# A change to a kernel

A Trainium2 kernel in raw Bass. Each change is traced through the code before it is run; then its result is given, and at the end why.

## The inputs

From the reference program:

~~~python
kernel_name = 'mk_prb_d1_jaxref_r8_52eec8'
~~~

The reference program's inputs, by name, type and shape:

~~~text
L0_attn_x: float32 [8, 1024, 128]
L0_attn_W_qkv: float32 [128, 384]
L0_attn_W_o: float32 [128, 128]
L0_ffn_centroids: float32 [8, 128]
L0_ffn_ln_g: float32 [8, 128]
L0_ffn_ln_b: float32 [8, 128]
L0_ffn_w1: float32 [8, 512, 128]
L0_ffn_b1: float32 [8, 512]
L0_ffn_w2: float32 [8, 128, 512]
L0_ffn_b2: float32 [8, 128]
~~~

## The kernel

This version passes the check below. Parts that the changes do not touch are left out, as marked.

~~~python
import concourse.bass as bass
from concourse import mybir
from contextlib import ExitStack
F32, BF16 = mybir.dt.float32, mybir.dt.bfloat16
I32, U32 = mybir.dt.int32, mybir.dt.uint32
ALU = mybir.AluOpType
ACT = mybir.ActivationFunctionType
AX = mybir.AxisListType.X
def reach(eng, sem, value):
    if value > 0:
        eng.wait_ge(sem, value)
def moe_attention_kernel(nc, x, w_qkv, w_o, centroids, ln_g, ln_b, w1, b1, w2, b2, out):
    B, L, D = x.shape
    E, F, _ = w1.shape
    P = 128
    H = 16
    DK = D // H
    NCH = L // P
    NT = B * NCH
    NTOK = B * L
    HALF = B // 2
    NQ = NT // HALF
    G = 4
    J = H // G
# ... lines 25 to 31 left out
    BATCH = G * HALF
    NB = NT // BATCH
    CH = 64
    NC = P // CH
    PAIRS = J // 2
    LATE = 9
    RT = 72
    assert RT >= NTOK // P + 1
    PAIR = 2
    NH = NT // PAIR
    ROUTED = LATE * HALF // PAIR
# ... lines 43 to 53 left out
    with ctx:
# ... lines 55 to 58 left out
        S = {}
        def s(name):
            if name not in S:
                S[name] = sem(name)
            return S[name]
# ... lines 64 to 79 left out
        ident = sb("ident", [P, P])
# ... lines 81 to 111 left out
        GW = 64
        state = sb("state", [P, B, GW])
        smid = sb("smid", [P, HALF, GW])
        dstate = sb("dstate", [P, NC, HALF, GW])
# ... lines 116 to 119 left out
        affT = sb("affT", [P, HALF * P])
        aff = sb("aff", [P, NT, E])
        rt1 = sb("rt1", [P, BATCH, E])
        rank = sb("rank", [P, BATCH, E])
        scan = sb("scan", [P, 2, BATCH, E], BF16)
        total = sb("total", [P, NT, E], BF16)
# ... lines 126 to 130 left out
        onesb = sb("onesb", [P, P], BF16)
# ... lines 132 to 135 left out
        cnt_i = sb("cnt_i", [P, E], I32)
        before = sb("before", [P, E, E])
# ... lines 138 to 158 left out
        BANK = 512
        sc = ctx.enter_context(nc.psum_tensor("sc", [P, G * BANK], F32))
# ... lines 161 to 167 stand in the diff
                           ap=[[2 * NC * HALF * G * PAIRS * SW, CH], [PAIRS * SW, HALF * G], [SW + DK, PAIRS], [1, DK]])
        def values_of(up, c):
            return vp[CH * c:CH * (c + 1), :].rearrange("p (q j d) -> p q j d", j=J, d=DK)[:, :, 2 * up:2 * up + 2, :]
        def by_act(h):
            return 1 if h < ROUTED else 0
        def inner(k):
            return SC[2 + k % 2] if k else FA
        def out_early(n):
            return n % 2 == 1 and n < 9
        block = ctx.enter_context(nc.Block())
        def expert_registers(eng):
            return [eng.alloc_register(f"expert{j}") for j in range(RING + 4)]
        def load_experts(eng, regs, i):
            eng.load(regs, eid_i[0:1, RING * i:RING * i + RING + 4])
            return [eng.snap(r, min_val=0, max_val=E - 1) for r in regs]
        @block.sync
        def _(sp):
# ... lines 185 to 204 left out
            def fill_tails():
# ... lines 206 to 208 left out
                regs = [sp.alloc_register(f"tail{e}") for e in range(E)]
# ... lines 210 to 227 left out
            def store_quad(n):
                c, half = n // 2, n % 2
                sp.wait_ge(s("res_ready"), n + 1)
# ... lines 231 to 256 left out
            sp.wait_ge(s("eid_ready"), 1)
            sp.wait_ge(s("tails"), 16 * (E + 1))
            for a in range(2):
                sp.wait_ge(s(f"scattered{a}"), 16 * NT // 2)
# ... lines 261 to 268 left out
        def _(pool):
            pool.memset(ident[:, :], 0.0).then_inc(s("pool_c"), 1)
# ... lines 271 to 299 left out
            pool.wait_ge(s("vz_zero1"), NC)
            sent = [0]
            def ln_norm(st, tiles):
# ... lines 303 to 309 left out
            def values_own(n):
                pool.wait_ge(s("v_sb"), n + 1)
                reach(pool, s("av_ps"), 2 * (n - 1))
# ... lines 313 to 318 stand in the diff
                pool.tensor_copy(own_columns(1, n % 2, 1), values_of(1, 1)).then_inc(s("vz_own"), 1)
                pool.wait_ge(s("vz_own"), n + 1)
            def mask_scores(h):
                pool.wait_ge(s("se_sb"), h + 1)
                pv = pr[:, h % 2, 0, :].rearrange("p (j t) -> p j t", t=CH)
                pool.tensor_tensor(pv, pv, bcast(causal[:, :], 1, PAIR * TW // CH), ALU.mult).then_inc(s("pr_even"), 1)
            def send_rows(count):
                for t in range(sent[0], min(NT, sent[0] + count)):
                    if t % BATCH == 0:
                        pool.wait_ge(s("route_done"), t // BATCH + 1)
                        pool.wait_ge(s("rows_done"), t // BATCH + 1)
# ... lines 330 to 333 left out
            def state_middle(n):
                half = n % 2
                pool.wait_ge(s("dsta_sb"), n + 1)
                reach(pool, s("inter_ps"), n)
                if n < 2:
                    pool.tensor_copy(smid[:, :, :], dstate[:, 0, :, :]).then_inc(s("smid_ready"), 1)
                else:
                    pool.tensor_tensor(smid[:, :, :], state[:, half * HALF:(half + 1) * HALF, :], dstate[:, 0, :, :],
                                       ALU.add).then_inc(s("smid_ready"), 1)
            def state_end(n):
                half = n % 2
                pool.wait_ge(s("dstb_sb"), n + 1)
                pool.wait_ge(s("smid_ready"), n + 1)
                reach(pool, s("intera_ps"), n - 1)
# ... lines 348 to 391 stand in the diff
            def scatter_out(k):
                a = k % DEEP
                pool.wait_ge(s("ye_ready"), k + 1)
                pool.indirect_dma_start(out_rows,
                                        bass.IndirectOffsetOnAxis(ap=xs[:, a, D + 2:D + 3].bitcast(U32), axis=0),
                                        ye[:, a, :], None, bounds_check=NTOK - 1, oob_is_err=False,
                                        compute_op=ALU.add).then_inc(s(f"out_done{a}"), 16)
# ... lines 399 to 401 left out
        def _(act):
            def ln_root(st):
# ... lines 404 to 409 left out
            def ln_norm(st, tiles):
# ... lines 411 to 417 left out
            def xT_copy(u, bank):
                act.wait_ge(s("xT_ps"), u + 1)
                nc.scalar.activation(xT[:, HALF * u:HALF * (u + 1), :],
                                     bank[:, :].rearrange("p (i t) -> p i t", t=P), ACT.Copy).then_inc(s("xT_sb"), 1)
            def affT_copy(b):
                act.wait_ge(s("affT_ps"), b + 1)
                reach(act, s("aff_ps"), b)
                nc.scalar.activation(affT[:, :], Y[0][:, :], ACT.Copy).then_inc(s("affT_sb"), 1)
            def q_expand(n, j):
                if j == 0:
                    act.wait_ge(s("q_ps"), n + 1)
# ... lines 429 to 433 left out
            def q_copy(n):
                reach(act, s("inter_ps"), n - 1)
                nc.scalar.activation(qT[:, n % 2, :], FA[:, :], ACT.Copy).then_inc(s("qT_sb"), 1)
            def k_square(n):
                act.wait_ge(s("kn_sb"), n + 1)
                reach(act, s("kvar_ready"), n)
                nc.scalar.activation(sq[:, :], kn[:, n % 2, :], ACT.Square).then_inc(s("sq_ready"), 1)
            def k_root(n):
                act.wait_ge(s("kvar_ready"), n + 1)
                reach(act, s("krs_ready"), n)
                nc.scalar.activation(kstd[:, :], kvar[:, :], ACT.Sqrt, scale=1.0 / DK, bias=eps[:, 0:1])\
                    .then_inc(s("kstd_ready"), 1)
            def second_root(b):
                act.wait_ge(s("var2_ready"), b + 1)
                tiles = slice(b * BATCH, (b + 1) * BATCH)
                nc.scalar.activation(tmp_nt2[:, tiles], tmp_nt[:, tiles], ACT.Sqrt, bias=eps[:, 0:1])\
                    .then_inc(s("std2_ready"), 1)
            def score_copy(h):
                act.wait_ge(s("sc_ps"), h + 1)
                reach(act, s("av_ps"), h - 1)
                nc.scalar.activation(pr[:, h % 2, 0, :], SC[0], ACT.Copy).then_inc(s("se_sb"), 1)
            def values_own(n):
                act.wait_ge(s("v_sb"), n + 1)
                reach(act, s("av_ps"), 2 * (n - 1))
                nc.scalar.activation(own_columns(0, n % 2, 0), values_of(0, 0), ACT.Copy)
                nc.scalar.activation(own_columns(1, n % 2, 1), values_of(1, 1), ACT.Copy).then_inc(s("vz_own"), 1)
            def values_across(n):
                act.wait_ge(s("v_sb"), n + 1)
                if n < 2:
                    act.wait_ge(s(f"vz_zero{n}"), NC)
# ... lines 464 to 466 left out
            def small_copy():
                act.wait_ge(s("small_ps"), 1)
                nc.scalar.activation(smallT[:, 0:NSM], Y[1][:, 0:NSM], ACT.Copy).then_inc(s("small_sb"), 1)
            def kT_copy(n):
                act.wait_ge(s("kT_ps"), n + 1)
                reach(act, s("sc_ps"), 2 * (n - 1))
                nc.scalar.activation(kT[:, n % 2, :], FB[:, :], ACT.Copy).then_inc(s("kT_sb"), 1)
            def kn_copy(n):
                act.wait_ge(s("kn_ps"), n + 1)
                reach(act, s("ds_ps"), n - 1)
# ... lines 477 to 482 stand in the diff
            nc.scalar.activation(junk[:, :], eps[:, :], ACT.Sqrt)
            ln_root(0)
            ln_norm(0, (0, 1))
            ln_root(1)
# ... lines 487 to 489 left out
            for j in range(J):
                q_expand(0, j)
            k_square(0)
            xT_copy(1, Y[0])
            k_root(0)
# ... lines 495 to 541 stand in the diff
                of = SC[k % 2][:, 0:P] if k > 1 else FB[:, k * P:(k + 1) * P]
                nc.scalar.activation(xsT[:, k % 2, :], of, ACT.Identity, scale=gT[:, bass.ds(e, 1)],
# ... lines 544 to 559 left out
            act.wait_ge(s("eid_ready"), 1)
            regs = expert_registers(act)
# ... lines 562 to 580 left out
        def _(dve):
            chain = [0]
            def link(ins):
                chain[0] += 1
                ins.then_inc(s("dve_chain"), 1)
                dve.wait_ge(s("dve_chain"), chain[0])
# ... lines 587 to 597 left out
            nc.vector.memset(smallT[:, NSM:2 * 32], 0.0).then_inc(s("small_sb"), 1)
# ... lines 599 to 601 left out
            def ln_stats(st, tiles):
# ... lines 603 to 608 left out
            def ln_moments(st):
# ... lines 610 to 614 left out
            def ln_inverse(st):
                c, lo, hi = STEPS[st]
                dve.wait_ge(s("std_ready"), st + 1)
                nc.vector.reciprocal(rstd[:, c * B + lo:c * B + hi], std[:, c % 2, lo:hi]).then_inc(s("rstd_ready"), 1)
                dve.wait_ge(s("rstd_ready"), st + 1)
            def ln_shift(st):
                c, lo, hi = STEPS[st]
                nc.vector.scalar_tensor_tensor(out=nmr[:, c * B + lo:c * B + hi], in0=mv[:, c * B + lo:c * B + hi, 0],
                                               scalar=-1.0, in1=rstd[:, c * B + lo:c * B + hi], op0=ALU.mult,
                                               op1=ALU.mult).then_inc(s("nmr_ready"), 1)
            def ln_norm(st, tiles):
# ... lines 626 to 634 left out
            nc.vector.tensor_reduce(out=gmask[:, :], in_=headmask[:, :].rearrange("p (g k) -> p k g", g=G), axis=AX,
                                    op=ALU.add).then_inc(s("masks_ready"), 1)
# ... lines 637 to 651 left out
            def kT_copy(n):
                dve.wait_ge(s("kT_ps"), n + 1)
                reach(dve, s("sc_ps"), 2 * (n - 1))
                nc.vector.tensor_copy(kT[:, n % 2, :], FB[:, :]).then_inc(s("kT_sb"), 1)
            def kn_copy(n):
                dve.wait_ge(s("kn_ps"), n + 1)
                reach(dve, s("ds_ps"), n - 1)
                nc.vector.tensor_copy(kn[:, n % 2, :], FB[:, :]).then_inc(s("kn_sb"), 1)
            def k_var(n):
                dve.wait_ge(s("sq_ready"), n + 1)
                nc.vector.tensor_reduce(out=kvar[:, :], in_=sq[:, :].rearrange("p (h d) -> p h d", d=DK), axis=AX,
                                        op=ALU.add).then_inc(s("kvar_ready"), 1)
            def k_rstd(n):
                dve.wait_ge(s("kstd_ready"), n + 1)
                nc.vector.reciprocal(krs[:, :], kstd[:, :]).then_inc(s("krs_ready"), 1)
            def v_scale(n, bank):
                dve.wait_ge(s("v_ps"), n + 1)
# ... lines 669 to 672 left out
                nc.vector.tensor_tensor(vp[:, :].rearrange("p (q d) -> p q d", d=DK),
                                        bank[:, :].rearrange("p (q d) -> p q d", d=DK), bcast(krs[:, :], 2, DK),
                                        ALU.mult).then_inc(s("v_sb"), 1)
            def score_mask(h):
                dve.wait_ge(s("sc_ps"), h + 1)
                reach(dve, s("av_ps"), h - 1)
                a = by_act(h)
                for b in range(PAIR if h == NH - 1 else 1):
                    w = slice(b * TW, (b + 1) * TW) if h == NH - 1 else slice(0, PAIR * TW)
                    j = (w.stop - w.start) // CH
                    nc.vector.tensor_tensor(pr[:, h % 2, a:G, w].rearrange("p g (j t) -> p g j t", t=CH),
                                            sc[:, a * BANK:G * BANK].rearrange("p (g w) -> p g w", w=BANK)[:, :, w]
                                            .rearrange("p g (j t) -> p g j t", t=CH),
                                            bcast(bcast(causal[:, :], 1, j), 1, G - a), ALU.mult).then_inc(s("so_sb"), 1)
# ... lines 687 to 693 stand in the diff
                nc.vector.tensor_tensor(dstate[:, 1, :, :], FA[:, 0:HALF * GW].rearrange("p (i k) -> p i k", k=GW),
                                        bcast(smask[:, :], 1, HALF), ALU.mult).then_inc(s("dstb_sb"), 1)
            def state_steps(n):
                st = state[:, (n % 2) * HALF:(n % 2 + 1) * HALF, :]
                dve.wait_ge(s("dsta_sb"), n + 1)
                reach(dve, s("inter_ps"), n)
                nc.vector.tensor_tensor(smid[:, :, :], st, dstate[:, 0, :, :], ALU.add).then_inc(s("smid_ready"), 1)
                if n < NQ - 2:
# ... lines 702 to 704 left out
                    nc.vector.tensor_tensor(st, smid[:, :, :], dstate[:, 1, :, :], ALU.add).then_inc(s("state_ready"), 1)
            def result(n):
                half = n % 2
                dve.wait_ge(s("out_ps"), n + 1)
                dve.wait_ge(s(f"resid_in{half}"), 16 * (n // 2 + 1))
                nc.vector.tensor_tensor(res[:, half, :, :], Y[n % 2][:, :].rearrange("p (i d) -> p i d", d=D),
                                        res[:, half, :, :], ALU.add).then_inc(s("res_ready"), 1)
            def w_transpose(e):
                dve.wait_ge(s(f"w_in{e % RAW}"), 32 * G * (e // RAW + 1))
                dve.wait_ge(s("v_ps"), 2 * e + 2)
                nc.vector.transpose(w1T_blocks(e), w1raw[:, e % RAW, :, :])
                nc.vector.transpose(w2T_blocks(e), w2raw[:, e % RAW, :, :].rearrange("p j (c a) -> p j c a", a=SQ))\
                    .then_inc(s("wts_ready"), 1)
            def over_e(v):
                return bcast(v, 2, E)
            def over_t(v, n=NT):
                return bcast(v, 1, n)
# ... lines 722 to 728 stand in the diff
                dve.wait_ge(s("aff_sb"), b + 1)
                link(nc.vector.tensor_reduce(out=rows[:, tiles, D + 1], in_=aff[:, tiles, :], axis=AX, op=ALU.max))
                link(nc.vector.tensor_tensor(rt1[:, :, :], aff[:, tiles, :], over_e(rows[:, tiles, D + 1]), ALU.is_ge))
                link(nc.vector.tensor_tensor(rt1[:, :, :], rt1[:, :, :], over_t(desc[:, :], BATCH), ALU.mult))
                link(nc.vector.tensor_reduce(out=top[:, tiles], in_=rt1[:, :, :], axis=AX, op=ALU.max))
                link(nc.vector.tensor_tensor(ohb[:, tiles, :], rt1[:, :, :], over_e(top[:, tiles]), ALU.is_equal))
            def count(b):
# ... lines 736 to 738 left out
                while step < BATCH:
# ... lines 740 to 742 left out
                    ins = nc.vector.tensor_tensor(nxt[:, step:BATCH, :], cur[:, step:BATCH, :],
# ... lines 744 to 754 left out
            def second_norm(b):
                tiles = slice(b * BATCH, (b + 1) * BATCH)
                link(nc.vector.tensor_tensor(tmp_nt[:, tiles], rstd[:, tiles], rstd[:, tiles], ALU.mult))
                nc.vector.tensor_tensor(tmp_nt[:, tiles], tmp_nt[:, tiles], mv[:, tiles, 1], ALU.mult)\
                    .then_inc(s("var2_ready"), 1)
            def second_rstd(b):
                tiles = slice(b * BATCH, (b + 1) * BATCH)
                dve.wait_ge(s("std2_ready"), b + 1)
                nc.vector.reciprocal(rows[:, tiles, D], tmp_nt2[:, tiles]).then_inc(s("rows_done"), 1)
# ... lines 764 to 771 stand in the diff
                dve.wait_ge(s("rank_sb"), b + 1)
                link(nc.vector.tensor_reduce(out=top[:, tiles], in_=rank[:, :, :], axis=AX, op=ALU.add))
                nc.vector.tensor_copy(pos_i[:, tiles], top[:, tiles]).then_inc(s("route_done"), 1)
            def tiles_of_experts():
                nc.vector.scalar_tensor_tensor(out=tail_i[:, :], in0=cnt_i[:, :], scalar=float(1 - P), in1=tail0_i[:, :],
                                               op0=ALU.add, op1=ALU.add).then_inc(s("tail_ready"), 1)
# ... lines 778 to 783 left out
            def slots_begun():
                link(nc.vector.tensor_scalar(cnt[:, 0, :], cnt[:, 0, :], -1.0, float(RT), ALU.mult, ALU.add))
                link(nc.vector.tensor_tensor(eidf, over_t(cnt[:, 1, :], NS), bcast(iotk[:, :], 2, E), ALU.is_le))
            def experts_of_slots():
                link(nc.vector.tensor_reduce(out=place[:, 0:NS], in_=eidf, axis=AX, op=ALU.add))
                link(nc.vector.tensor_scalar(eid_i[:, 2:NS + 2], place[:, 0:NS], float(E - 1), None, ALU.min))
            def places_of_slots():
                link(nc.vector.tensor_tensor(eidf, eidf, over_t(cnt[:, 0, :], NS), ALU.mult))
            def slots_placed():
                link(nc.vector.tensor_reduce(out=place[:, 0:NS], in_=eidf, axis=AX, op=ALU.add))
                link(nc.vector.tensor_tensor(place[:, 0:NS], place[:, 0:NS], iotk[:, :], ALU.add))
                nc.vector.tensor_scalar(place_i[:, 0:NS], place[:, 0:NS], float(E * RT), None, ALU.min)\
                    .then_inc(s("eid_ready"), 1)
            def se_scale(k):
# ... lines 798 to 802 left out
            def se_weights(k, e):
                reach(dve, s("d_ps"), k - 2)
                nc.vector.tensor_copy(ws[:, k % 3, :], wts[:, bass.ds(e * WE, WE)]).then_inc(s("ws_ready"), 1)
            def se_shift(k, e):
# ... lines 807 to 809 left out
                nc.vector.scalar_tensor_tensor(out=yb[:, k % 2, :], in0=b2b[:, e, :], scalar=xs[:, a, D + 1:D + 2],
                                               in1=xs[:, a, 0:D], op0=ALU.mult, op1=ALU.add).then_inc(s("yb_ready"), 1)
            def se_result(k):
# ... lines 813 to 816 left out
                nc.vector.scalar_tensor_tensor(out=ye[:, a, :], in0=banks[k % 2][:, 0:D],
                                               scalar=xs[:, a, D + 1:D + 2], in1=yb[:, k % 2, :], op0=ALU.mult,
                                               op1=ALU.add).then_inc(s("ye_ready"), 1)
# ... lines 820 to 823 left out
            k_var(0)
            ln_moments(2)
            k_rstd(0)
            v_scale(0, Y[1])
# ... lines 828 to 906 stand in the diff
            dve.wait_ge(s("b2_in"), 16)
            for i in range(ROUNDS):
                if i:
                    e = load_experts(dve, regs, i)
# ... lines 911 to 921 left out
        def _(pe):
            mm = nc.tensor.matmul
# ... lines 924 to 928 left out
            def small_transpose():
                pe.wait_ge(s("small_in"), 16 * (FC + 3))
                nc.tensor.transpose(Y[1][:, 0:NSM], small[:, :], ident[0:NSM, 0:NSM]).then_inc(s("small_ps"), 1)
            def x_transpose(u, bank):
# ... lines 933 to 940 left out
            def affinities(b):
                n = 2 * b + 1
                pe.wait_ge(s("res_ready"), n)
                pe.wait_ge(s("xT_sb"), HALF * (b + 1))
                pe.wait_ge(s("small_sb"), 2)
                for g in range(G):
                    u = G * b + g
                    last = mm(Y[0][32 * g:32 * (g + 1), :], cenT, xT[:, HALF * u:HALF * (u + 1), :]
                              .rearrange("p i t -> p (i t)"), start=True, stop=True)
# ... lines 950 to 974 stand in the diff
            def k_transpose(n):
                pe.wait_ge(s("kT_sb"), n + 1)
                for i in range(HALF):
                    last = nc.tensor.transpose(FB[:, i * D:(i + 1) * D], kT[:, n % 2, i * P:(i + 1) * P], ident[:, :])
                last.then_inc(s("kn_ps"), 1)
            def v_project(n, bank):
                if n:
                    pe.wait_ge(s("kn_sb"), n + 1)
                for i in range(HALF):
                    last = mm(bank[:, i * D:(i + 1) * D], xT[:, HALF * n + i, :], wqkv[:, 2 * D:3 * D], start=True, stop=True)
                last.then_inc(s("v_ps"), 1)
# ... lines 986 to 1004 stand in the diff
                last.then_inc(s("ds_ps"), 1)
            def scores(h):
# ... lines 1007 to 1012 left out
                for b in range(PAIR):
                    i = h % 2 * PAIR + b
                    for c in range(NC):
                        tok = slice(i * P + CH * c, i * P + CH * (c + 1))
                        at = b * TW + c * PAIRS * CH
                        for up in range(2):
                            for g in range(G):
                                r = slice(SW * g, SW * (g + 1))
                                last = mm(SC[g][CH * up:CH * (up + 1), at:at + PAIRS * CH],
                                          kT[r, n % 2, tok], qx[r, n % 2, i, 2 * up:2 * up + 2, CH * c:CH * (c + 1)],
                                          start=True, stop=True)
# ... lines 1024 to 1035 stand in the diff
                        for a in range(P // GW):
                            r = slice(GW * a, GW * (a + 1))
                            last = mm(Y[half][r, i * P:i * P + CH], state[r, half * HALF + i, :],
                                      qT[r, half, i * P:i * P + CH], start=(i == 0), stop=False)
                    last.then_inc(s("intera_ps"), 1)
            def inter_second(n):
                half = n % 2
                pe.wait_ge(s("smid_ready"), n + 1)
                pe.wait_ge(s("qT_sb"), n + 1)
                for i in range(HALF):
# ... lines 1046 to 1058 stand in the diff
                pe.wait_ge(s("so_sb"), h + 1)
                for b in range(PAIR):
                    i = h % 2 * PAIR + b
                    if b and h == NH - 1:
                        pe.wait_ge(s("so_sb"), NH + 1)
                    for c in range(NC):
                        for p in range(PAIRS):
                            for g in range(G):
                                k = b * TW + (c * PAIRS + p) * CH
# ... lines 1068 to 1074 stand in the diff
                for i in range(HALF):
                    last = mm(Y[n % 2][:, i * D:(i + 1) * D], y[:, n % 2, i * P:(i + 1) * P], wo[:, :], start=True, stop=True)
                last.then_inc(s("out_ps"), 1)
# ... lines 1078 to 1090 stand in the diff
            pe.wait_ge(s("wqkv_in"), 16)
            pe.wait_ge(s("xT_sb"), 1)
            q_project(0)
            pe.wait_ge(s("wqkv_ready"), 1)
            kT_project(0)
            x_transpose(1, Y[0])
# ... lines 1097 to 1138 stand in the diff
                to = SC[k % 2][:, 0:P] if k > 1 else FB[:, k * P:(k + 1) * P]
                nc.tensor.transpose(to, xss[:, k % 2, :], ident[:, :]).then_inc(s("sex_ps"), 1)
# ... lines 1141 to 1148 left out
            def se_down(k):
                pe.wait_ge(s("ht_sb"), k + 1)
                reach(pe, s("ye_ready"), k - 1)
                for c in range(FC):
                    last = mm(banks[k % 2][:, 0:D], ht[:, k % 2, c * P:(c + 1) * P],
# ... lines 1154 to 1160 stand in the diff
            pe.wait_ge(s("qT_sb"), NQ)
            se_up(0)
            pe.wait_ge(s("se_sb"), ROUTED)
# ... lines 1164 to 1190 left out
~~~

## The check

Each version is built for the chip and then run in the instruction-level simulator with its race detector on. The run must end, and the outputs must be finite and agree with the reference within bounds. A version can fail by a data race, a semaphore race, a deadlock, NaN or inf, wrong values, a read of memory that it has not written, or a refusal by the build. The simulator fills memory that was never written with NaN and refuses most reads of bytes that still belong to an earlier tile.

## Change 1, to the kernel above

~~~diff
--- before.py
+++ after.py
@@ -161,7 +161,7 @@
         SC = [sc[:, g * BANK:(g + 1) * BANK] for g in range(G)]
         banks = [ctx.enter_context(nc.psum_tensor(f"bank{i}", [P, BANK], F32)) for i in range(4)]
         FA, FB, Y = banks[0], banks[1], banks[2:4]
-        RANK = HALF * GW
+        RANK = 0
         def own_columns(up, par, c):
             v = vz[CH * up:CH * (up + 1), par, c, 0, 0, 0, 2 * DK * up:2 * DK * up + DK]
             return bass.AP(tensor=vz, offset=v.offset,
@@ -313,6 +313,7 @@
                 if n == 0:
                     pool.wait_ge(s("vz_zero0"), NC)
                 reach(pool, s("pr_even"), min(2 * n, ROUTED))
+                reach(pool, s("state_ready"), n)
                 for a in range(2):
                     reach(pool, s(f"scattered{a}"), 16 * ((sent[0] + 1 - a) // 2))
                 pool.tensor_copy(own_columns(0, n % 2, 0), values_of(0, 0))
@@ -348,44 +349,26 @@
                 pool.tensor_tensor(state[:, half * HALF:(half + 1) * HALF, :], smid[:, :, :], dstate[:, 1, :, :],
                                    ALU.add).then_inc(s("state_ready"), 1)
             values_own(0)
-            for h in range(ROUTED):
-                n = h // 2
-                mask_scores(h)
-                if h % 2 == 0:
-                    state_middle(n)
-                    state_end(n)
-                    if n > 3:
-                        send_rows(1)
-                    if n + 1 < NCH:
-                        ln_norm(n + 2, range(4))
-                        ln_norm(n + 2, (4,))
-                    else:
-                        pool.wait_ge(s("q_ps"), n + 2)
-                        send_rows(1)
-                else:
-                    if n + 1 >= NCH:
-                        send_rows(1)
-                    if n + 1 < LATE:
-                        values_own(n + 1)
-                    if n >= 3:
-                        send_rows(2)
-            for h in range(ROUTED, NH):
-                n = h // 2
-                pool.wait_ge(s("sc_ps"), h + 1)
-                send_rows(1)
-                if h % 2 == 0:
-                    pool.wait_ge(s("av_ps"), h)
-                    send_rows(1)
-                    if n + 1 < NQ:
-                        pool.wait_ge(s("q_ps"), n + 2)
-                        send_rows(1)
-                elif n + 1 < NQ:
-                    pool.wait_ge(s("v_ps"), n + 2)
-                    send_rows(1)
-                    pool.wait_ge(s("inter_ps"), n + 1)
-                    send_rows(1)
-                    pool.wait_ge(s("out_ps"), n)
-                    send_rows(1)
+            for n in range(LATE):
+                norm = n + 1 < NCH
+                mask_scores(2 * n)
+                if n >= 3:
+                    send_rows(3 if norm else 3)
+                if norm:
+                    ln_norm(n + 2, range(4))
+                    ln_norm(n + 2, (4,))
+                mask_scores(2 * n + 1)
+                state_middle(n)
+                if not norm:
+                    send_rows(2)
+                state_end(n)
+                if n + 1 < LATE:
+                    values_own(n + 1)
+            for n in range(LATE, NQ - 1):
+                pool.wait_ge(s("av_ps"), 2 * n)
+                send_rows(4)
+                pool.wait_ge(s("sc_ps"), 2 * n + 2)
+                send_rows(3)
             assert sent[0] == NT
             for half in range(2):
                 pool.wait_ge(s(f"attn_out{half}"), 16 * NCH)
@@ -477,6 +460,7 @@
                 nc.scalar.activation(kn[:, n % 2, :], FB[:, :], ACT.Copy).then_inc(s("kn_sb"), 1)
             def y_copy(n):
                 act.wait_ge(s("av_ps"), 2 * n + 2)
+                act.wait_ge(s("inter_ps"), n + 1)
                 reach(act, s("out_ps"), n - 1)
                 nc.scalar.activation(y[:, n % 2, :], Y[n % 2][:, :], ACT.Copy).then_inc(s("y_sb"), 1)
             act.wait_ge(s("eps_ready"), 1)
@@ -495,47 +479,44 @@
             score_copy(0)
             q_copy(0)
             values_across(0)
-            for h in range(NH):
-                n = h // 2
+            ln_root(2)
+            for n in range(NQ):
                 more = n + 1 < NQ
                 norm = n + 1 < NCH
-                if h % 2 and more:
+                if n and by_act(2 * n):
+                    score_copy(2 * n)
+                if norm:
+                    ln_norm(n + 2, (5, 6))
+                if n:
+                    y_copy(n - 1)
+                if more:
+                    kT_copy(n + 1)
                     q_expand(n + 1, 0)
+                    kn_copy(n + 1)
+                    k_square(n + 1)
                     q_expand(n + 1, 1)
-                if h and by_act(h):
-                    score_copy(h)
-                if h % 2 == 0:
-                    if more:
-                        kT_copy(n + 1)
-                    if norm:
-                        ln_root(n + 2)
-                    if n:
-                        y_copy(n - 1)
-                    if more:
-                        kn_copy(n + 1)
-                        k_square(n + 1)
-                    if norm:
-                        ln_norm(n + 2, (5, 6))
-                    if n in (2, 4, 6, 8):
-                        second_root(n // 2 - 1)
-                else:
-                    if more:
-                        k_root(n + 1)
-                        for j in range(2, J):
-                            q_expand(n + 1, j)
-                    if n < 8 and n % 2 == 1:
-                        affT_copy(n // 2)
-                    if more:
-                        q_copy(n + 1)
-                    if more:
-                        values_across(n + 1)
-                    if norm:
-                        xT_copy(2 * n + 2, FA)
-                        xT_copy(2 * n + 3, FB)
-                    if more and n + 1 >= LATE:
-                        values_own(n + 1)
-                    if n == 0:
-                        small_copy()
+                if by_act(2 * n + 1):
+                    score_copy(2 * n + 1)
+                if more:
+                    k_root(n + 1)
+                    for j in range(2, J):
+                        q_expand(n + 1, j)
+                    q_copy(n + 1)
+                if n == 0:
+                    small_copy()
+                if n < 8 and n % 2 == 1:
+                    affT_copy(n // 2)
+                if n in (2, 4, 6, 8):
+                    second_root(n // 2 - 1)
+                if norm:
+                    xT_copy(2 * n + 2, FA)
+                    xT_copy(2 * n + 3, Y[(n + 1) % 2])
+                if more:
+                    values_across(n + 1)
+                if n + 2 < NCH:
+                    ln_root(n + 3)
+                if more and n + 1 >= LATE:
+                    values_own(n + 1)
             def se_xT(k, e):
                 act.wait_ge(s("sex_ps"), max(k + 1, 2))
                 reach(act, s("h_ps"), k - 1)
@@ -687,7 +668,8 @@
             def dstate_first(n):
                 dve.wait_ge(s("ds_ps"), n + 1)
                 reach(dve, s("smid_ready"), n)
-                nc.vector.tensor_tensor(dstate[:, 0, :, :], Y[n % 2][:, 0:HALF * GW].rearrange("p (i k) -> p i k", k=GW),
+                nc.vector.tensor_tensor(dstate[:, 0, :, :], (FB if n else Y[0])[:, 0:HALF * GW]
+                                        .rearrange("p (i k) -> p i k", k=GW),
                                         bcast(smask[:, :], 1, HALF), ALU.mult).then_inc(s("dsta_sb"), 1)
             def dstate_second(n):
                 reach(dve, s("state_ready"), n)
@@ -722,7 +704,7 @@
             def aff_copy(b):
                 dve.wait_ge(s("aff_ps"), b + 1)
                 nc.vector.tensor_copy(aff[:, b * BATCH:(b + 1) * BATCH, :].rearrange("p (g i) e -> p i g e", g=G),
-                                      Y[0][:, :].rearrange("p (i g r) -> p i g r", i=HALF, g=G)[:, :, :, 0:E])\
+                                      FB[:, :].rearrange("p (i g r) -> p i g r", i=HALF, g=G)[:, :, :, 0:E])\
                     .then_inc(s("aff_sb"), 1)
             def choose(b):
                 tiles = slice(b * BATCH, (b + 1) * BATCH)
@@ -764,8 +746,8 @@
             def ranks(b):
                 dve.wait_ge(s("rank_ps"), b + 1)
                 if b == NB - 1:
-                    link(nc.vector.tensor_scalar(cnt_i[:, :], FA[:, RANK + BATCH * E:RANK + BATCH * E + E], float(P - 1), None, ALU.add))
-                nc.vector.tensor_tensor(rank[:, :, :], FA[:, RANK:RANK + BATCH * E].rearrange("p (t e) -> p t e", e=E),
+                    link(nc.vector.tensor_scalar(cnt_i[:, :], FB[:, RANK + BATCH * E:RANK + BATCH * E + E], float(P - 1), None, ALU.add))
+                nc.vector.tensor_tensor(rank[:, :, :], FB[:, RANK:RANK + BATCH * E].rearrange("p (t e) -> p t e", e=E),
                                         ohb[:, b * BATCH:(b + 1) * BATCH, :], ALU.mult).then_inc(s("rank_sb"), 1)
             def places(b):
                 tiles = slice(b * BATCH, (b + 1) * BATCH)
@@ -828,79 +810,74 @@
             nc.vector.tensor_scalar(notbefore[:, :], ones_v[:, :], 1.0, None, ALU.subtract)
             nc.vector.tensor_copy(iotk[:, :], iot_i[:, :])
             nc.vector.tensor_copy(rows[:, :, D + 2].bitcast(I32), id_i[:, :])
-            for h in range(NH):
-                n = h // 2
+            for n in range(NQ):
                 more = n + 1 < NQ
                 norm = n + 1 < NCH
                 stat = n + 2 < NCH
-                if h % 2 == 0:
-                    if n == NQ - 1:
-                        dstate_first(n)
-                        score_mask(h)
-                    else:
-                        score_mask(h)
-                        dstate_first(n)
-                    if n < NQ - 2:
-                        dstate_second(n)
-                    if n in (3, 5, 7, 9):
-                        ranks(n // 2 - 1)
-                    if n >= LATE:
-                        state_steps(n)
-                    if norm:
-                        ln_inverse(n + 2)
-                        ln_shift(n + 2)
-                        ln_norm(n + 2, (7,))
-                    if stat:
-                        ln_stats(n + 3, range(4))
-                    if n in (2, 4, 6):
-                        second_norm(n // 2 - 1)
-                        choose(n // 2 - 1)
-                    if n in (3, 5, 7, 9):
-                        places(n // 2 - 1)
-                    if 7 <= n < 7 + E:
-                        w_transpose(n - 7)
-                    if n == LATE:
-                        tiles_of_experts()
-                    if n == LATE + 1:
-                        slots_begun()
-                    if n == LATE + 2:
-                        experts_of_slots()
-                    if n == LATE + 3:
-                        places_of_slots()
-                    if n == LATE + 4:
-                        slots_placed()
-                    if n and out_early(n):
-                        result(n - 1)
-                else:
-                    if more:
-                        k_var(n + 1)
-                    score_mask(h)
-                    if more:
-                        k_rstd(n + 1)
-                        v_scale(n + 1, FB)
-                    if n == NQ - 1:
-                        dve.wait_ge(s("wts_ready"), E)
-                        se_weights(0, e[2])
-                        se_weights(1, e[3])
-                        se_scale(0)
-                        se_scale(1)
-                    if n and not out_early(n):
-                        result(n - 1)
-                    if n == NQ - 2:
-                        regs = expert_registers(dve)
-                        dve.wait_ge(s("eid_ready"), 1)
-                        e = load_experts(dve, regs, 0)
-                    if n in (2, 4, 6, 8):
-                        count(n // 2 - 1)
-                        second_rstd(n // 2 - 1)
-                    if stat:
-                        ln_stats(n + 3, range(4, B))
-                        ln_moments(n + 3)
-                    if n < 8 and n % 2 == 1:
-                        aff_copy(n // 2)
-                    if n == 7:
-                        second_norm(NB - 1)
-                        choose(NB - 1)
+                early = n < 8
+                if norm:
+                    ln_inverse(n + 2)
+                    ln_shift(n + 2)
+                if n == 0:
+                    dstate_first(n)
+                score_mask(2 * n)
+                if n:
+                    dstate_first(n)
+                if n < NQ - 2:
+                    dstate_second(n)
+                if n in (3, 5, 7, 9):
+                    ranks(n // 2 - 1)
+                if n in (2, 4, 6, 8):
+                    aff_copy(n // 2 - 1)
+                if n >= LATE:
+                    state_steps(n)
+                if norm:
+                    ln_norm(n + 2, (7,))
+                if n in (3, 5, 7, 9):
+                    places(n // 2 - 1)
+                if stat:
+                    ln_stats(n + 3, range(4))
+                if n in (2, 4, 6, 8):
+                    second_norm(n // 2 - 1)
+                    choose(n // 2 - 1)
+                if 7 <= n < 7 + E:
+                    w_transpose(n - 7)
+                if n == LATE:
+                    tiles_of_experts()
+                if n == LATE + 1:
+                    slots_begun()
+                if n == LATE + 2:
+                    experts_of_slots()
+                if n == LATE + 3:
+                    places_of_slots()
+                if n == LATE + 4:
+                    slots_placed()
+                if more:
+                    k_var(n + 1)
+                if n and early:
+                    result(n - 1)
+                score_mask(2 * n + 1)
+                if more:
+                    k_rstd(n + 1)
+                    v_scale(n + 1, FB)
+                if n == NQ - 1:
+                    dve.wait_ge(s("wts_ready"), E)
+                    se_weights(0, e[2])
+                    se_weights(1, e[3])
+                    se_scale(0)
+                    se_scale(1)
+                if not early:
+                    result(n - 1)
+                if n == NQ - 2:
+                    regs = expert_registers(dve)
+                    dve.wait_ge(s("eid_ready"), 1)
+                    e = load_experts(dve, regs, 0)
+                if stat:
+                    ln_stats(n + 3, range(4, B))
+                    ln_moments(n + 3)
+                if n in (2, 4, 6, 8):
+                    count(n // 2 - 1)
+                    second_rstd(n // 2 - 1)
             se_scale(2)
             result(NQ - 1)
             dve.wait_ge(s("sc_ps"), NH)
@@ -950,25 +927,25 @@
                 last.then_inc(s("affT_ps"), 1)
             def affinities_back(b):
                 pe.wait_ge(s("affT_sb"), b + 1)
+                pe.wait_ge(s("dsta_sb"), 2 * b + 3)
                 for i in range(HALF):
-                    last = nc.tensor.transpose(Y[0][:, i * P:(i + 1) * P], affT[:, i * P:(i + 1) * P], ident[:, :])
+                    last = nc.tensor.transpose(FB[:, i * P:(i + 1) * P], affT[:, i * P:(i + 1) * P], ident[:, :])
                 last.then_inc(s("aff_ps"), 1)
-            def first_left(n):
-                pe.wait_ge(s("xT_sb") if n + 1 < NCH else s("qT_sb"), 2 * n + 3 if n + 1 < NCH else n + 2)
-            def second_left(n):
-                pe.wait_ge(s("xT_sb") if n + 1 < NCH else s("v_sb"), 2 * n + 4 if n + 1 < NCH else n + 2)
             def q_project(n):
                 if n:
                     pe.wait_ge(s("dstb_sb"), min(n, NQ - 2))
-                if n in (4, 6, 8, 10):
-                    pe.wait_ge(s("rank_sb"), n // 2 - 1)
+                    pe.wait_ge(s("qT_sb"), n)
                 mm(FA[:, :], wqkv[:, 0:D], xT[:, HALF * n:HALF * (n + 1), :].rearrange("p i t -> p (i t)"), start=True,
                    stop=True).then_inc(s("q_ps"), 1)
             def kT_project(n):
                 if n == 1:
                     pe.wait_ge(s("kn_sb"), 1)
                 elif n:
-                    second_left(n - 2)
+                    pe.wait_ge(s("dsta_sb"), n)
+                if n in (3, 5, 7, 9):
+                    pe.wait_ge(s("aff_sb"), n // 2)
+                if n in (4, 6, 8, 10):
+                    pe.wait_ge(s("rank_sb"), n // 2 - 1)
                 pe.wait_ge(s("xT_sb"), n + 1)
                 mm(FB[:, :], wqkv[:, D:2 * D], xT[:, HALF * n:HALF * (n + 1), :].rearrange("p i t -> p (i t)"), start=True,
                    stop=True).then_inc(s("kT_ps"), 1)
@@ -986,19 +963,14 @@
             def state_step(n):
                 pe.wait_ge(s("kn_sb"), n + 1)
                 pe.wait_ge(s("v_sb"), n + 1)
-                bank_y_free(n)
                 if n == 0:
-                    pe.wait_ge(s("qT_sb"), 1)
                     pe.wait_ge(s("xT_sb"), 2)
-                else:
-                    first_left(n - 1)
-                if n == 1:
-                    pe.wait_ge(s("small_sb"), 2)
-                if n in (3, 5, 7, 9):
-                    rank_tokens(n // 2 - 1)
+                elif n < NCH:
+                    pe.wait_ge(s("xT_sb"), 2 * n + 1)
+                pe.wait_ge(s("qT_sb"), n + 1)
                 for i in range(HALF):
                     for a in range(P // GW):
-                        for c, bank in ((0, Y[n % 2]), (1, FA))[:2 if n < NQ - 2 else 1]:
+                        for c, bank in ((0, FB if n else Y[0]), (1, FA))[:2 if n < NQ - 2 else 1]:
                             r, k = slice(CH * c, CH * (c + 1)), slice(i * D + GW * a, i * D + GW * (a + 1))
                             last = mm(bank[GW * a:GW * (a + 1), i * GW:(i + 1) * GW], kn[r, n % 2, k], vp[r, k], start=True,
                                       stop=True)
@@ -1024,12 +996,14 @@
                 last.then_inc(s("sc_ps"), 1)
             def bank_y_free(n):
                 reach(pe, s("res_ready"), n - 1)
-                if n % 2 == 0 and 2 <= n <= 8:
-                    pe.wait_ge(s("aff_sb"), n // 2)
+                if n < NCH:
+                    pe.wait_ge(s("xT_sb"), 2 * n + 2)
+                if n == 8:
+                    pe.wait_ge(s("affT_sb"), NB)
             def inter_first(n):
                 half = n % 2
                 if n >= 2:
-                    pe.wait_ge(s("dsta_sb"), n + 1)
+                    bank_y_free(n)
                     pe.wait_ge(s("state_ready"), n - 1)
                     pe.wait_ge(s("qT_sb"), n + 1)
                     for i in range(HALF):
@@ -1046,13 +1020,16 @@
                     for a in range(P // GW):
                         r = slice(GW * a, GW * (a + 1))
                         last = mm(Y[half][r, i * P + CH:(i + 1) * P], smid[r, i, :], qT[r, half, i * P + CH:(i + 1) * P],
-                                  start=False, stop=False)
+                                  start=False, stop=(i == HALF - 1 and n < NQ - 1))
                 last.then_inc(s("inter_ps"), 1)
             def products(h):
                 n = h // 2
                 half = n % 2
                 if h % 2 == 0:
-                    pe.wait_ge(s("dsta_sb"), n + 1)
+                    if n == 0:
+                        pe.wait_ge(s("dsta_sb"), 1)
+                    if n == 1:
+                        bank_y_free(1)
                     pe.wait_ge(s("vz_own"), n + 1)
                     pe.wait_ge(s("vz_across"), n + 1)
                 pe.wait_ge(s("pr_even"), min(h + 1, ROUTED))
@@ -1068,7 +1045,7 @@
                                 last = mm(Y[half][SW * g:SW * (g + 1), i * P + CH * c:i * P + CH * (c + 1)],
                                           vz[:, half, c, i, g, p, :], pr[:, h % 2, g, k:k + CH],
                                           start=(n < 2 and i == 0 and c == 0 and p == 0),
-                                          stop=(i == HALF - 1 and c == NC - 1 and p == PAIRS - 1))
+                                          stop=(h == NH - 1 and i == HALF - 1 and c == NC - 1 and p == PAIRS - 1))
                 last.then_inc(s("av_ps"), 1)
             def output(n):
                 pe.wait_ge(s("y_sb"), n + 1)
@@ -1078,13 +1055,14 @@
             def rank_tokens(b):
                 tiles = slice(b * BATCH, (b + 1) * BATCH)
                 pe.wait_ge(s("counted"), b + 1)
-                to = FA[:, RANK:RANK + BATCH * E]
+                pe.wait_ge(s("dsta_sb"), 2 * b + 4)
+                to = FB[:, RANK:RANK + BATCH * E]
                 mm(to, notbefore[:, :], ohb[:, tiles, :].rearrange("p t e -> p (t e)"), start=True, stop=False)
                 mm(to, onesb[:, :], total[:, tiles, :].rearrange("p t e -> p (t e)"), start=False, stop=False)
                 last = mm(to.rearrange("p (t e) -> p t e", e=E), onesb[:, :], bcast(base[:, :], 1, BATCH), start=False,
                           stop=True)
                 if b == NB - 1:
-                    last = mm(FA[:, RANK + BATCH * E:RANK + BATCH * E + E], onesb[:, :], total[:, NT - 1, :], start=True, stop=True)
+                    last = mm(FB[:, RANK + BATCH * E:RANK + BATCH * E + E], onesb[:, :], total[:, NT - 1, :], start=True, stop=True)
                 last.then_inc(s("rank_ps"), 1)
             x_transpose(0, SC[0])
             keep_busy(9)
@@ -1097,42 +1075,50 @@
             k_transpose(0)
             v_project(0, Y[1])
             pe.wait_ge(s("wo_in"), 16)
-            for h in range(NH):
-                n = h // 2
+            for n in range(NQ):
                 more = n + 1 < NQ
                 norm = n + 1 < NCH
-                scores(h)
-                if h % 2 == 0:
-                    if more:
-                        kT_project(n + 1)
+                early = n < 8
+                scores(2 * n)
+                if n:
+                    products(2 * n - 1)
                     state_step(n)
-                    if h:
-                        products(h - 1)
+                    inter_second(n - 1)
                     inter_first(n)
-                    if more:
-                        k_transpose(n + 1)
-                    if n and out_early(n):
-                        output(n - 1)
-                    if more:
-                        q_project(n + 1)
-                else:
-                    products(h - 1)
-                    if n < 8 and n % 2 == 1:
-                        affinities(n // 2)
-                    if more:
-                        v_project(n + 1, FB)
-                    inter_second(n)
-                    if n and not out_early(n):
-                        output(n - 1)
-                    if norm:
-                        pe.wait_ge(s("qT_sb"), n + 2)
-                        x_transpose(2 * n + 2, FA)
-                        pe.wait_ge(s("v_sb"), n + 2)
-                        x_transpose(2 * n + 3, FB)
-                    if n < 8 and n % 2 == 1:
-                        affinities_back(n // 2)
-                    if n == 0:
-                        small_transpose()
+                if n in (2, 4, 6, 8):
+                    affinities_back(n // 2 - 1)
+                if n in (3, 5, 7, 9):
+                    rank_tokens(n // 2 - 1)
+                if more:
+                    kT_project(n + 1)
+                if n == 0:
+                    state_step(0)
+                if more:
+                    q_project(n + 1)
+                    k_transpose(n + 1)
+                if n and early:
+                    output(n - 1)
+                if n == 0:
+                    small_transpose()
+                scores(2 * n + 1)
+                products(2 * n)
+                if n < 8 and n % 2 == 1:
+                    affinities(n // 2)
+                if more:
+                    v_project(n + 1, FB)
+                if not early:
+                    output(n - 1)
+                if norm:
+                    pe.wait_ge(s("qT_sb"), n + 2)
+                    x_transpose(2 * n + 2, FA)
+                    if n:
+                        pe.wait_ge(s("res_ready"), n)
+                        if n % 2:
+                            pe.wait_ge(s("affT_sb"), n // 2 + 1)
+                    else:
+                        pe.wait_ge(s("small_sb"), 2)
+                    x_transpose(2 * n + 3, Y[(n + 1) % 2])
+            inter_second(NQ - 1)
             def se_trans(k):
                 pe.wait_ge(s("xss_ready"), k + 1)
                 reach(pe, s("sex_sb"), k - 1)
@@ -1154,7 +1140,7 @@
                               ws[:, k % 3, F + c * D:F + (c + 1) * D], start=(c == 0), stop=(c == FC - 1))
                 last.then_inc(s("d_ps"), 1)
             products(NH - 1)
-            pe.wait_ge(s("v_sb"), NQ)
+            pe.wait_ge(s("dsta_sb"), NQ)
             se_trans(0)
             se_trans(1)
             output(NQ - 1)
~~~

### Trace

1. The diff, in order.
- `RANK = 0`: column base of the rank product.
- Pool `values_own`: one more wait, `state_ready`.
- Pool loop: `mask_scores`, `ln_norm`, `state_*`, `send_rows` reordered, with new row counts.
- ACT `y_copy`: extra wait on `inter_ps`. ACT loop: per n instead of per h, with `ln_root` one step ahead and the second x copy from `Y[(n+1)%2]`.
- DVE `dstate_first`, `aff_copy`, `ranks`: banks become FB (Y[0] for dstate at n=0). DVE loop is rebuilt.
- PE: `affinities_back`, `rank_tokens` and the first-chunk state product go to FB. Waits change in `q_project`, `kT_project`, `state_step`, `bank_y_free`, `inter_first`, `products`. Stop flags move; the loop is rebuilt; `inter_second(n-1)` runs in step n. The tail waits on `dsta_sb`.

2. Sizes. `affT_sb` reaching NB for odd n<8 gives NB=4. Names and ranges agree with B=8, HALF=4, BATCH=16, NT=64, NCH=8, NQ=16, NH=32, ROUTED=18.
Pool rows: n=3..8 send 3 each (18), n=7 and 8 send 2 more (22), n=9..14 send 7 each (42). The total is 64, so `assert sent[0] == NT` holds.

3. Bank FB at step n. It holds v(n) from the previous step, then `state_step(n)`, optionally affinities or rank, then kT(n+1), kn(n+1), v(n+1).
- `state_step` waits `v_sb` n+1, so `v_scale(n)` has read FB.
- `affinities_back(b)` at n=2b+2 waits `dsta_sb` 2b+3 = n+1; `rank_tokens(b)` at n=2b+3 waits 2b+4 = n+1. Both follow `dstate_first(n)`.
- `kT_project(m)`, m=n+1, waits `dsta_sb` m, plus `aff_sb` m//2 for m=3,5,7,9 (1 to 4) and `rank_sb` m//2-1 for m=4,6,8,10 (1 to 4). Each is exactly the batch just written.
- At m=1 the state product is not in FB, and `kn_sb` 1 covers the older contents.
- The last rank batch also has counts at column BATCH*E; DVE reads them in a linked instruction before the one that raises `rank_sb`.
FB is ordered.

4. Bank FA. At step n: state chunk 1, q(n+1), x unit 2n+2.
- `state_step(n)` waits `xT_sb` 2n+1 (unit 2n, copied in step n-1) and `qT_sb` n+1.
- `q_project(n+1)` waits `dstb_sb` min(n+1,14) and `qT_sb` n+1. `dstate_second` runs for n=0..13, so 14 is reachable.
- `x_transpose(2n+2, FA)` waits `qT_sb` n+2. `q_copy` follows every `q_expand` of that chunk on ACT, which the Trainium skill gives as a strict FIFO, and its increment is on its own completion.
Closed.

5. Banks Y. Does the second x unit overwrite live data?
- n=0: Y[1] holds small; PE waits `small_sb` 2, which needs both ACT's copy and DVE's memset. `small_transpose` itself follows `state_step(0)`, whose `v_sb` 1 says v(0) left Y[1].
- n=2: Y[1] held output(1); `res_ready` 2 is `result(1)`.
- n=1,3,5: Y[0] holds affinities; PE waits `affT_sb` n//2+1. Affinities waits `res_ready` n, so output(n-1) is gone.
- n=7: no x unit, but `bank_y_free(8)` waits `affT_sb` 4.
- The next use at n+1 waits `xT_sb` 2(n+1)+2, which is unit 2n+3. At n=1 `products(2)` calls `bank_y_free(1)`; at n=0 `products(0)` waits `dsta_sb` 1.
Closed.

6. Accumulation. For n>=2 `inter_first(n)` starts with i==0 for each 64-row block and precedes `products(2n)`. For n<2 the first product of each g starts its quadrant. `inter_second(n)` now follows `products(2n+1)` and adds with start=False. Its stop sits at i=HALF-1. For n=15 `inter_second` precedes `products(31)`, which carries the stop. `y_copy` now needs both `av_ps` 2n+2 and `inter_ps` n+1, so no partial sum is copied early.

7. Does the delayed `inter_second` endanger smid, state or qT?
`state_middle(n)` waits `inter_ps` n, so `inter_second(n-1)` has read smid. `state_end(n)` waits `intera_ps` n-1; for n=2 that is the first `inter_first`, the reader of state[0]. `q_copy(n+1)` waits `inter_ps` n, so the same parity of qT is free. dstate is guarded by `smid_ready` n and `state_ready` n.

8. Deadlock, step 0. DVE asks `ds_ps` 1 before `score_mask(0)`. PE runs `scores(0)`, `kT_project(1)`, `state_step(0)`; these need `kn_sb` 1, `xT_sb` 2, `qT_sb` 1, all from ACT before its loop. `q_project(1)` needs `dstb_sb` 1, which DVE produces without `scores(1)`. `ln_inverse(2)` needs `ln_root(2)`, now issued before the loop, after DVE's earlier `ln_moments(2)`.

9. Deadlock, step 3. PE: `scores(6)`, `products(5)`, `state_step(3)`, `inter_second(2)` (`smid_ready` 3, Pool step 2), `inter_first(3)` (`res_ready` 2, `xT_sb` 8, `state_ready` 2), `rank_tokens(0)` (`counted` 1 from DVE step 2, `dsta_sb` 4). DVE then does `ranks(0)`, `places(0)`. Pool blocks on `route_done` 1 after `mask_scores(6)`, before its `ln_norm(5)`; nothing DVE does before `places(0)` asks for that norm. `result(2)` follows output(2), whose `y_copy(2)` needs only items already done. ACT's `ln_root(6)` comes after the x copies and waits on DVE's end of step 3; DVE's step 4 then waits for it. No cycle.

10. Steps 7 to 9. At n=7, t=16 needs `route_done` 2, from n=5. `result(7)` falls late in step 8, and `bank_y_free(9)` waits `res_ready` 8, served there. DVE takes over smid at n=9: `dstate_first(9)` waits `smid_ready` 9 and `dstate_second(9)` waits `state_ready` 9, so Pool's last increments precede DVE's. `state_steps(9)` waits `inter_ps` 9, issued by PE before its rank work. `inter_first(15)` needs `state_ready` 14 = 9+5.

11. Last steps. If E=8, `w_transpose(7)` at n=14 waits `v_ps` 16. PE reaches `v_project(15)` after `scores(29)` and `products(28)`, which need `score_mask(28)`, already issued; kn(15) comes from ACT without `k_var(15)`. After the loop `inter_second(15)` has `smid_ready` 16. `se_trans` overwrites FB after `dsta_sb` 16. `output(15)` follows `inter_ps` 16 and `av_ps` 32.

12. Handover of `vz_own` from Pool to ACT at n=9: ACT waits `v_sb` 10; whether `v_scale` first waits the older `vz_own` lies in lines left out. The ninth Pool increment is the old handover point too, since LATE did not move. The bodies of `ln_norm`, `x_transpose` and `scores` are likewise unseen; consumption per chunk keeps its order.

13. Weighing. No failure follows from the printed lines. The riskiest access is `x_transpose(2n+3, Y[(n+1)%2])` over a bank shared with output and affinities, closed by `res_ready` n, `affT_sb` n//2+1 and the `xT_sb` wait in `bank_y_free`. What remains is a race through an unseen wait. The forecast is a pass.

Verdict before the run: it passes the check (chance of passing: 77 in 100).

### Result

The version passed the check. It also gave the right result on a Trainium2 chip.

## Why change 1 passed

A near version failed with a data race:

~~~text
RaceCondition: Serialization hazard (Pool instruction with Q7 core 4 reading SBUF partitions 64-79 then Pool instruction with Q7 core 0 reading SBUF partitions 64-79): the earlier instruction is Pool instruction #33 and engine Pool is only synchronized with Pool instructions through #32 when the current instruction issues; two Q7 cores both reading, or both writing, the same 16 SBUF partitions at the same time can corrupt data and hang the Pool engine (seen on trn2 hardware). Make the Pool engine wait for the earlier instruction's completion before it issues the current one.
Earlier instruction:
[cut]
~~~

From that version to this one:

~~~diff
--- before.py
+++ after.py
@@ -314,4 +314,5 @@
                     pool.wait_ge(s("vz_zero0"), NC)
                 reach(pool, s("pr_even"), min(2 * n, ROUTED))
+                reach(pool, s("state_ready"), n)
                 for a in range(2):
                     reach(pool, s(f"scattered{a}"), 16 * ((sent[0] + 1 - a) // 2))
@@ -814,5 +815,5 @@
                 norm = n + 1 < NCH
                 stat = n + 2 < NCH
-                early = n < 7
+                early = n < 8
                 if norm:
                     ln_inverse(n + 2)
@@ -1078,5 +1079,5 @@
                 more = n + 1 < NQ
                 norm = n + 1 < NCH
-                early = n < 7
+                early = n < 8
                 scores(2 * n)
                 if n:
~~~

The easiest place to break was Pool. The new loop issues `state_end(n)` immediately before `values_own(n + 1)`. `state_end` covers 128 partitions, so core 4 reads 64-79. `values_of(1, 1)` starts at partition 64, so in that `tensor_copy` core 0 reads 64-79.

The near version's message describes this conflict: "Q7 core 4 reading" then "Q7 core 0 reading" partitions 64-79, with Pool synchronized only through #32 and not #33. It cuts off the instruction text; likely #33 is `state_end(0)` and the later one is the second copy of `values_own(1)`. The rule comes from the message: Pool must wait for the earlier instruction's completion. The Trainium skill agrees that consecutive Pool instructions are no barrier between cores.

Of the differing lines, only `reach(pool, s("state_ready"), n)` concerns this pair. For `values_own(n + 1)` it asks `n + 1`, exactly the increments of `state_end(0)` to `state_end(n)`.

In the earlier kernel `mask_scores(2n + 1)` came just before `values_own(n + 1)`, with only a `send_rows(1)` between them at n=7, and `reach(pool, s("pr_even"), min(2 * n, ROUTED))` asked `2n + 2`, that mask's completion. The new order puts `state_middle` and `state_end` after the mask, so that wait no longer covers them.

The trace in hindsight. The forecast was right, but the trace missed the risk that the near version exposes. Step 1 lists the `state_ready` wait in `values_own`, and no later step tests why it is there; step 13 ranks `x_transpose` as riskiest instead. Steps 3 to 7 carried the pass, by ordering the reuse of FB, FA and Y and the delayed `inter_second`.

Step 8 goes too far where it takes `kn_sb` 1 from ACT: the call that copies kn(0) is not printed, and DVE defines a `kn_copy` that its loop never calls, so DVE is the likelier source. Its list also omits `v_sb` 1, which `state_step(0)` waits for and DVE's `v_scale(0, Y[1])` raises. Its conclusion stands, because `k_square(0)` waits for `kn_sb` 1 before ACT's loop and `v_scale(0, Y[1])` precedes DVE's loop. Step 11 assumes `E=8`, and step 12 leaves the older `vz_own` wait and several bodies open. The simulator pass settles those doubts for the checker; the chip run shows a right result there.

To carry over. When Pool instructions are reordered, compare the start partitions of neighbouring operands: if different Q7 cores touch the same 16 partitions, find a wait on the completion of the instruction now directly in front, because a wait on an older one no longer covers it.
